# A change to a kernel

A Trainium2 kernel in raw Bass. Each change is traced through the code before it is run; then its result is given, and at the end why.

## The inputs

The reference program's inputs, by name, type and shape:

~~~text
x: float32 [2, 1024, 256]
ctx_1024: float32 [2, 77, 256]
mask_BxS2_bf0: bool [2, 77]
g_xattn: float32 [1]
g_ffn: float32 [1]
L0_xattn_wq: float32 [256, 256]
L0_xattn_bq: float32 [256]
L0_xattn_wk: float32 [256, 256]
L0_xattn_bk: float32 [256]
L0_xattn_wv: float32 [256, 256]
L0_xattn_bv: float32 [256]
L0_xattn_wo: float32 [256, 256]
L0_xattn_bo: float32 [256]
L0_ffn_Wr: float32 [256, 8]
L0_ffn_br: float32 [8]
L0_ffn_ln_g: float32 [256]
L0_ffn_ln_b: float32 [256]
L0_ffn_W1: float32 [8, 256, 1024]
L0_ffn_b1: float32 [8, 1024]
L0_ffn_W2: float32 [8, 1024, 256]
L0_ffn_b2: float32 [8, 256]
~~~

## The kernel

This version passes the check below. Parts that the changes do not touch are left out, as marked.

~~~python
from contextlib import ExitStack
import concourse.bass as bass
from concourse import mybir
F32 = mybir.dt.float32
F32R = mybir.dt.float32r
BF16 = mybir.dt.bfloat16
I32 = mybir.dt.int32
U8 = mybir.dt.uint8
ALU = mybir.AluOpType
ACT = mybir.ActivationFunctionType
AX = mybir.AxisListType
B, S, D = 2, 1024, 256
H, DH = 16, 16
LK = 77
E, F = 8, 1024
T = B * S
NT = T // 128
TPB = NT // B
NS = NT + E - 1
NC = 10
HK = H * LK
PW = 520
NEG = -1.0e30
EPS = 1e-5
ROUND = 1.5 * 2.0 ** 30
CONST_COLS = [
    ("ident", 128), ("bdm", 8), ("causal", LK),
    ("w8", 8), ("w8m", 8), ("k128", 24), ("tri8", 64), ("iota23", NS), ("iota128", 128),
    ("pcol", 1), ("p32", 1), ("t1", NT), ("mhalf", 1),
]
CONST_AT = {}
_at = 0
for _n, _w in CONST_COLS:
    CONST_AT[_n] = (_at, _at + _w)
    _at += _w
CONST_W = _at
def chunk_head(c):
    return min((128 * c) // LK, H - 3)
class Queues:
    def __init__(self, sems):
        self.sems = sems
        self.items = {k: [] for k in sems}
        self.count = {k: 0 for k in sems}
        self.level = 0
        self.only_if = None
    def put(self, eng, fn, *waits, inc=True):
        self.items[eng].append((fn, [w for w in waits if w is not None], inc, self.level, self.only_if))
        if inc:
            self.count[eng] += 1
        return (self.sems[eng], self.count[eng])
    def emit(self, name, eng, goes_on=None, otherwise=None, holds=None, tick=None):
# ... lines 52 to 54 left out
        def run(items):
            for fn, waits, inc, *_ in items:
                need = {}
                for sem, v in waits:
                    if passed.get(id(sem), 0) < v and need.get(id(sem), (None, 0))[1] < v:
                        need[id(sem)] = (sem, v)
                for sem, v in need.values():
                    eng.wait_ge(sem, v)
                    passed[id(sem)] = v
                ins = fn(eng)
                if inc:
                    ins.then_inc(self.sems[name], 1)
        items, at = self.items[name], 0
        while at < len(items):
# ... lines 69 to 72 left out
            end = at
            while end < len(items) and items[end][3:] == (level, only_if):
                end += 1
            if only_if is None:
                run(items[at:end])
            else:
                before = dict(passed)
                with eng.If(holds(only_if)):
# ... lines 81 to 92 left out
def flamingo(nc, x, ctx_in, mask, g_x, g_f, wq, bq, wk, bk, wv, bv, wo, bo,
             Wr, br, ln_g, ln_b, W1, b1, W2, b2, consts, sel, out):
    scratch = nc.dram_tensor("rows_dram", [T, PW], F32, kind="Internal").ap()
    x_rows = x.rearrange("b s d -> (b s) d")
    out_rows = out.rearrange("b s d -> (b s) d")
    with ExitStack() as ctx:
        tiles_only = ExitStack()
        def sb(name, shape, dt=F32, to=ctx):
            return to.enter_context(nc.sbuf_tensor(name, shape, dt))
        def sbt(name, shape, dt=F32):
            return sb(name, shape, dt, tiles_only)
        def sem(name):
            return ctx.enter_context(nc.semaphore(name))
# ... lines 106 to 109 left out
        idxg = sb("idxg", [128, NS], I32)
        idxs = sb("idxs", [128, NS], I32)
# ... lines 112 to 114 left out
        b96 = sb("b96", [128, F + D], BF16)
# ... lines 116 to 130 left out
        VB = sbt("VB", [128, B, NC, 51])
# ... lines 132 to 135 left out
        onesb = sbt("onesb", [128, 128], BF16)
# ... lines 137 to 139 left out
        XX = sbt("XX", [128, 4, 128])
        QT = sbt("QT", [128, 2, 128])
        mx = sbt("mx", [128, 2, H])
        Pb = sbt("Pb", [128, 2, NC * 128])
        PT = sbt("PT", [128, 2, NC, 128])
        rden = sbt("rden", [128, 2, H])
        On = sbt("On", [128, D])
        OT = sbt("OT", [128, 2, 128])
# ... lines 148 to 150 left out
        oh = sbt("oh", [128, NT, E], BF16)
        dsp = xh[:, :, :].rearrange("p n d -> p (n d)")
        bst = xs[:, 0:5, :].rearrange("p t d -> p (t d)")
        at = {"W1": [W1s, 6 * 2048], "W2": [W2s, 6 * 2048]}
        def stage(w, n, parts=128):
            buf, lo = at[w]
            at[w][1] = lo + n
            return buf[0:parts, lo:lo + n]
# ... lines 159 to 168 left out
        KT = stage("W2", 2 * B * LK).rearrange("p (m b k) -> p m b k", m=2, b=B)
        KV = stage("W2", 2 * B * LK).rearrange("p (m b k) -> p m b k", m=2, b=B)
        vnat = stage("W2", B * H * 17, LK).rearrange("p (b h w) -> p b h w", b=B, w=17)
        brow = stage("W2", 128, 8)
        KI = stage("W2", B * LK).rearrange("p (b k) -> p b k", b=B)
        upper = stage("W1", 128)
        def cv(name):
            a, b_ = CONST_AT[name]
            return cst[:, a:b_]
        ident = cv("ident")
        pS = ctx.enter_context(nc.psum_tensor("pS", [128, 4, 512], F32))
        pT = ctx.enter_context(nc.psum_tensor("pT", [128, 2, 512], F32))
        pA = ctx.enter_context(nc.psum_tensor("pA", [128, 512], F32))
        pB = ctx.enter_context(nc.psum_tensor("pB", [128, 512], F32))
        q = Queues({n: sem(f"s_{n}") for n in ("pe", "act", "dve", "pool", "sp")})
        put = q.put
        dsem = {}
        def load(eng, key, dst, src, *waits):
            s = dsem[key] = sem(f"d_{key}")
            put(eng, lambda e: e.dma_start(dst, src).then_inc(s, 16), *waits, inc=False)
            return (s, 16)
        def mm(o, l, r, *waits, start=True, stop=True, inc=True, skip=False):
            return put("pe", lambda e: e.matmul(o, l, r, start=start, stop=stop, skip_group_check=skip),
                       *waits, inc=inc)
        def tr(o, i, *waits, inc=True, idn=None):
            n = i.shape[0]
            idn = ident if idn is None else idn
            return put("pe", lambda e: e.transpose(o, i, idn[0:n, 0:n]), *waits, inc=inc)
        def cp(eng, o, i, *waits):
            if eng == "act":
                return put("act", lambda e: e.activation(o, i, ACT.Copy), *waits)
            return put(eng, lambda e: e.tensor_copy(o, i), *waits)
        def act(o, i, f, *waits, **kw):
            return put("act", lambda e: e.activation(o, i, f, **kw), *waits)
        def ts(eng, o, i, s1, s2, o0, o1, *waits):
            if o1 is None:
                return put(eng, lambda e: e.tensor_scalar(o, i, s1, None, o0), *waits)
            return put(eng, lambda e: e.tensor_scalar(o, i, s1, s2, o0, o1), *waits)
        def tt(eng, o, a, b_, op, *waits):
            return put(eng, lambda e: e.tensor_tensor(o, a, b_, op), *waits)
        def stt(o, a, s, b_, o0, o1, *waits):
            return put("dve", lambda e: e.scalar_tensor_tensor(out=o, in0=a, scalar=s, in1=b_, op0=o0, op1=o1),
                       *waits)
        def red(o, i, op, *waits):
            return put("dve", lambda e: e.tensor_reduce(o, i, AX.X, op), *waits)
        w_nat = {"wq": wq, "wk": wk, "wv": wv, "wo": wo}
        def load_w(eng, n):
            return load(eng, n, wr4[n], w_nat[n].rearrange("(k p) d -> p k d", p=128))
        def load_x(c):
            return load("sp", f"x{c}", xs[:, 4 * c:4 * c + 4, :],
                        x_rows[512 * c:512 * c + 512, :].rearrange("(t p) d -> p t d", p=128))
# ... lines 220 to 224 left out
        for j, (n, a) in enumerate((("bq", bq), ("bk", bk), ("lng", ln_g), ("lnb", ln_b))):
            d_bc[n] = load("sp" if j < 2 else "pool", n, brow[2 * j:2 * j + 2, :], a.rearrange("(k p) -> k p", p=128))
        bqc, bkc, lgc, lbc = (bcol[:, 2 * j:2 * j + 2] for j in range(4))
        d_w["wq"] = load_w("sp", "wq")
        d_x[0] = load_x(0)
        d_cst = load("act", "cst", cst[:, 128:CONST_W], consts[:, 128:CONST_W])
        d_w["wv"] = load_w("sp", "wv")
        d_sel = load("sp", "sel", selv, sel[0:LK, 0:NC * 128])
        d_bm = load("sp", "bm", bmask, sel[:, NC * 128:NC * 179])
        d_w["wo"] = load_w("sp", "wo")
        d_gx = load("pool", "gx", gx[:, 0:1], g_x.partition_broadcast(128))
        d_gf = load("pool", "gf", gx[:, 1:2], g_f.partition_broadcast(128))
        d_bv = load("pool", "bv", bvb, bv.partition_broadcast(128))
        d_bo = load("sp", "bo", bob[:, :], bo.partition_broadcast(128))
        d_br = load("sp", "br", brb[:, :], br.partition_broadcast(128))
        d_wr = load("sp", "wr", wrs[:, :, :], Wr.rearrange("(k p) e -> p k e", p=128))
        for c in range(1, 4):
            d_x[c] = load_x(c)
        d_up = load("sp", "up", upper, sel[:, NC * 179:NC * 179 + 128])
        d_W1, d_W2 = [], []
        def load_expert(e_, *waits):
            d_W1.append(load("sp", f"W1_{e_}", W1s[:, 2048 * e_:2048 * e_ + 2048].rearrange("p (k f) -> p k f", k=2),
                             W1[e_].rearrange("(k p) f -> p k f", p=128), *waits))
            d_W2.append(load("sp", f"W2_{e_}", W2s[:, 2048 * e_:2048 * e_ + 2048].rearrange("p (k f) -> p k f", k=8),
                             W2[e_].rearrange("(k p) f -> p k f", p=128), *waits))
        for e_ in range(6):
            load_expert(e_)
        v2 = valid[:, :, :].rearrange("p b k -> p (b k)")
        t_v = ts("dve", v2, maskr[:, :], -1.0, 1.0, ALU.mult, ALU.add, d_mr)
        nb, nall, aall, nbc, rn, oma = (vm[:, 0:2], vm[:, 2:3], vm[:, 3:4], vm[:, 4:6], vm[:, 6:8], vm[:, 8:9])
        t_nb = red(nb, valid[:, :, :], ALU.add, t_v)
        t = tt("dve", nall, nb[:, 0:1], nb[:, 1:2], ALU.add, t_nb)
        t_a = ts("dve", aall, nall, 0.0, None, ALU.is_equal, None, t)
        t_oma = ts("dve", oma, aall, -NEG, NEG, ALU.mult, ALU.add, t_a)
        t = ts("dve", nbc, nb, 1.0, None, ALU.max, None, t_nb)
        t_rn = put("dve", lambda e: e.reciprocal(rn, nbc), t)
        free = {"A": None, "B": None, "S0": None, "S1": None, "T0": None, "T1": None}
        bank = {"A": pA, "B": pB, "S0": pS[:, 0, :], "S1": pS[:, 2, :], "T0": pT[:, 0, :], "T1": pT[:, 1, :]}
        def w_transposed(n, bk_, eng):
            for k in range(2):
                for m in range(2):
                    t = tr(bank[bk_][:, 256 * k + 128 * m:256 * k + 128 * m + 128],
                           wr4[n][:, m, 128 * k:128 * k + 128], d_w[n], free[bk_], d_id, inc=(k == 1 and m == 1))
            dst, src = wT[n][:, :, :].rearrange("p k d -> p (k d)"), bank[bk_]
            if n == "wo":
                t_wT[n] = ts(eng, dst, src[:, :], tg[:, 0:1], None, ALU.mult, None, t, t_tg)
            else:
                t_wT[n] = cp(eng, dst, src[:, :], t)
            free[bk_] = t_wT[n]
        t_wT = {}
        for b in range(B):
            for k in range(2):
                t = tr(pA[:, 160 * k + LK * b:160 * k + LK * b + LK], ctxs[0:LK, b, 128 * k:128 * k + 128],
                       d_ctx, d_id, inc=(b == B - 1 and k == 1))
        t_ctxT = cp("act", ctxT, pA[:, 0:320].rearrange("p (k n) -> p k n", k=2)[:, :, 0:B * LK], t)
        free["A"] = t_ctxT
        w_transposed("wk", "T0", "act")
        for m in range(2):
            for k in range(2):
                t_kp = mm(pA[:, 160 * m:160 * m + B * LK], wT["wk"][:, k, 128 * m:128 * m + 128], ctxT[:, k, :],
                          t_wT["wk"], t_ctxT, free["A"], start=(k == 0), stop=(k == 1), inc=(m == 1 and k == 1))
        t = tr(pB[:, 0:8], brow, *d_bc.values(), d_id, inc=False)
        for b in range(B):
            t = tr(pB[0:LK, 32 + 32 * b:64 + 32 * b], valid[0:32, b, :], t_v, inc=(b == 1))
        t_bcol = cp("dve", bcol[:, :], pB[:, 0:8], t)
        t_vc = free["B"] = ts(
            "dve", vcol[0:LK, :], pB[0:LK, 32:96].rearrange("p (b n) -> p b n", b=B)[:, :, 0], aall[0:LK, :],
            None, ALU.add, None, t, t_a)
        w_transposed("wq", "T1", "act")
        t_tg = act(tg[:, :], gx[:, :], ACT.Tanh, d_gx, d_gf)
        for m in range(2):
# ... lines 296 to 300 left out
        KVf = KV.rearrange("p m b k -> p m (b k)")
        t = tt("dve", KVf, KT.rearrange("p m b k -> p m (b k)"), v2.unsqueeze(1).broadcast_to([128, 2, B * LK]),
               ALU.mult, t_k)
        t = red(ksum.rearrange("p (m b) -> p m b", m=2), KV, ALU.add, t)
        t_mean = tt("dve", kmean.rearrange("p (m b) -> p m b", m=2), ksum.rearrange("p (m b) -> p m b", m=2),
                    rn.unsqueeze(1).broadcast_to([128, 2, B]), ALU.mult, t, t_rn)
        t_kbd = {}
        def keys(b, m, eng):
            u = stt(KT[:, m, b, :], KI[:, b, :], kmean[:, 2 * m + b:2 * m + b + 1], KV[:, m, b, :], ALU.mult, ALU.add,
                    t_mean, t_inv)
            t_kbd[b, m] = tt(eng, Kbd[:, b, m, :].rearrange("p (j k) -> p j k", j=8),
                             KT[:, m, b, :].unsqueeze(1).broadcast_to([128, 8, LK]),
                             cv("bdm").unsqueeze(2).broadcast_to([128, 8, LK]), ALU.mult, u, d_cst)
        t_bias0 = {}
        def mask_bias(b):
            t = ts("dve", scr[:, 80:157], valid[:, b, :], -1.0, 1.0, ALU.mult, ALU.add, t_v, t_bias0.get(b - 1))
            t = tt("dve", scr[:, 160:160 + LK], scr[:, 80:157], cv("causal"), ALU.max, t, d_cst)
            t_bias0[b] = ts("dve", bias0[:, b, :], scr[:, 160:160 + LK], oma, None, ALU.mult, None, t, t_oma)
        def values():
            w_transposed("wv", "T1", "act")
            for b in range(B):
                for k in range(2):
                    t = mm(pB[0:LK, 256 * b:256 * b + 256], ctxT[:, k, LK * b:LK * b + LK], wT["wv"][:, k, :],
                           t_wT["wv"], t_ctxT, free["B"], start=(k == 0), stop=(k == 1), inc=(b == 1 and k == 1))
            t1 = None
            for b in range(B):
                u = tt("dve", vtmp, pB[0:LK, 256 * b:256 * b + 256], bvb[0:LK, :], ALU.add, t, d_bv, t1)
# ... lines 328 to 344 left out
        def poison():
            t_pz = t_bias0[B - 1]
            for b in range(B):
                seen = scr[:, 0:LK]
                t = stt(seen, cv("causal"), 1.0, valid[:, b, :], ALU.is_lt, ALU.mult, d_cst, t_v, t_pz)
                t = red(cz[:, 2 * b:2 * b + 1], seen, ALU.add, t)
                t_pz = tt("dve", cz[:, 2 * b:2 * b + 1], cz[:, 2 * b:2 * b + 1], aall, ALU.add, t, t_a)
                t_c1 = tt("dve", cz[:, 2 * b + 1:2 * b + 2], nb[:, b:b + 1], aall, ALU.add, t_nb)
            t = put("dve", lambda e: e.reciprocal(cz[:, :], cz[:, :]), t_c1, t_pz)
            return ts("dve", pois[:, :], cz[:, :], 0.0, None, ALU.mult, None, t)
        tok = {}
        mhalf = cv("mhalf")
        rsem = [sem(f"d_row{n}") for n in range(3)]
        def ln1(i):
            j = i % 4
            t = put("dve", lambda e: e.bn_stats(st[:, j, 0:6], xs[:, i, :]), d_x[i // 4])
            t = put("dve", lambda e: e.bn_aggr(mv1[:, j, 0:2], st[:, j, 0:6]), t)
            t = ts("pool", mv1[:, j, 2:3], mv1[:, j, 1:2], EPS, None, ALU.add, None, t)
            tok["r1", i] = tt("pool", mv1[:, j, 3:4], mv1[:, j, 2:3], mhalf, ALU.pow, t, d_cst)
        def ln1b_xh(i):
            j = i % 4
            tok["xh", i] = ts("dve", xh[:, i % 2, :], xs[:, i, :], mv1[:, j, 0:1], mv1[:, j, 3:4], ALU.subtract,
                              ALU.mult, tok["r1", i], tok.get(("xT_pe", i - 2)))
        def ln1b_xb(i):
            tok["xb", i] = tt("pool", xs[:, i, :], xs[:, i, :], bob[:, :], ALU.add, tok["xh", i], t_bo)
        def xx_pe(i, j):
            parts = [(0, i, "xT_pe", xh, ("xh", i))] if i < NT else []
            parts += [(2, j, "xlT_pe", xl, ("xl", j))] if j >= 0 else []
            for at, n, key, src, made in parts:
                for k in range(2):
                    t = tr(pA[:, 128 * (at + k):128 * (at + k) + 128], src[:, n % 2, 128 * k:128 * k + 128], tok[made],
                           free["A"], inc=(k == 1))
                tok[key, n] = t
            lo, hi = 128 * parts[0][0], 128 * parts[-1][0] + 256
            u = cp("act", XX[:, :, :].rearrange("p k n -> p (k n)")[:, lo:hi], pA[:, lo:hi], t,
                   tok.get(("Q_pe", i - 1)), tok.get(("lg_pe", j - 1)))
            tok["xT", i] = tok["xlT", j] = free["A"] = u
        def q_pe(i):
            for m in range(2):
                o = (pA, bank["T0"])[m][:, 0:128]
                for k in range(2):
                    t = mm(o, wT["wq"][:, k, 128 * m:128 * m + 128], XX[:, k, :], tok["xT", i],
                           free["AT"[m] + "0"[0:m]], t_wT["wq"], start=(k == 0), stop=(k == 1), inc=(k == 1))
                tok["Q", i, m] = free["AT"[m] + "0"[0:m]] = act(
                    QT[:, m, :], o, ACT.Identity, t, t_bcol, tok.get(("S_pe", i - 1, m)), bias=bqc[:, m:m + 1])
            tok["Q_pe", i] = t
        def s_pe(i, m):
            b, first = i // TPB, i % TPB == 0
            for n in range(2):
                o = pS[:, 2 * m + n, 0:308]
                t = mm(o, QT[:, m, :], Kbd[:, b, m, 308 * n:308 * n + 308], tok["Q", i, m], free[f"S{m}"], t_kbd[b, m],
                       stop=not first, inc=(n == 1 and not first))
                if first:
                    t = mm(o.rearrange("p (h k) -> p h k", h=4), identb[:, :],
                           bias0[:, b, :].unsqueeze(1).broadcast_to([128, 4, LK]), t_idb, t_bias0[b], start=False,
                           inc=(n == 1))
            tok["S_pe", i, m] = t
        def smax(i, m):
            s4 = pS[:, 2 * m:2 * m + 2, 0:308].rearrange("p n (h k) -> p n h k", h=4)
            mxv = mx[:, i % 2, 8 * m:8 * m + 8].rearrange("p (n h) -> p n h", n=2)
            t = red(mxv, s4, ALU.max, tok["S_pe", i, m])
            p4 = Pb[:, i % 2, 616 * m:616 * m + 616].rearrange("p (n h k) -> p n h k", n=2, h=4)
            t = tt("dve", p4, s4, mxv.unsqueeze(3).broadcast_to([128, 2, 4, LK]), ALU.subtract, t,
                   tok.get(("PT_pe", i - 2)))
            free[f"S{m}"] = t
            tok["Sm", i, m] = t
        def sexp(i, m):
            p2 = Pb[:, i % 2, 616 * m:616 * m + 616]
            tok["P", i, m] = act(p2, p2, ACT.Exp, tok["Sm", i, m], scale=0.25)
        def pt_pe(i, g):
            bk_ = ("T0", "T1", "T0")[g]
            cs = range(4 * g, min(4 * g + 4, NC))
            for c in cs:
                n = min(128, HK - 128 * c)
                last = min(128 * c + 127, HK - 1)
                t = tr(bank[bk_][0:n, 128 * (c - 4 * g):128 * (c - 4 * g) + 128], Pb[:, i % 2, 128 * c:128 * c + n],
                       tok["P", i, 0 if last < 616 else 1], free[bk_], inc=(c == cs[-1]))
            if g == 2:
                tok["PT_pe", i] = t
            w = tok.get(("PV_pe", i - 2))
            if g < 2:
                u = cp("act", PT[:, i % 2, 4 * g:4 * g + 4, :].rearrange("p c n -> p (c n)"), bank[bk_][:, :], t, w)
            else:
                cp("act", PT[:, i % 2, 8, :], bank[bk_][:, 0:128], t, w)
                u = cp("act", PT[0:80, i % 2, 9, :], bank[bk_][0:80, 128:256], t, w)
            tok["PT", i, g] = free[bk_] = u
        def pv_pe(i):
            b = i // TPB
            for c in range(NC):
                n = min(128, HK - 128 * c)
                h0 = chunk_head(c)
                t = mm(pB[:, 17 * h0:17 * h0 + 51], PT[0:n, i % 2, c, :], VB[0:n, b, c, :], tok["PT", i, c // 4],
                       free["B"], t_vb, start=(c == 0), stop=(c == NC - 1), inc=(c == NC - 1), skip=True)
            tok["PV_pe", i] = t
        def norm(i):
            t = tok["PV_pe", i]
            o3 = pB[:, 0:272].rearrange("p (h w) -> p h w", h=H)
            t = ts("dve", rden[:, i % 2, :].unsqueeze(2), o3[:, :, 16:17], 1e-30, None, ALU.max, None, t)
            t = put("dve", lambda e: e.reciprocal(rden[:, i % 2, :], rden[:, i % 2, :]), t)
            tok["On", i] = free["B"] = tt(
                "dve", On[:, :].rearrange("p (h d) -> p h d", h=H), o3[:, :, 0:16],
                rden[:, i % 2, :].unsqueeze(2).broadcast_to([128, H, 16]), ALU.mult, t, tok.get(("OT_pe", i - 1)))
        def ot_pe(i):
            for k in range(2):
                t = tr(pA[:, 128 * k:128 * k + 128], On[:, 128 * k:128 * k + 128], tok["On", i], free["A"],
                       inc=(k == 1))
            tok["OT_pe", i] = t
            tok["OT", i] = free["A"] = cp("act", OT[:, :, :].rearrange("p k n -> p (k n)"), pA[:, 0:256], t,
                                          tok.get(("pr_pe", i - 1)))
        def pr_pe(i):
            for k in range(2):
                t = mm(pB[:, 0:256], OT[:, k, :], wT["wo"][:, k, :], tok["OT", i], free["B"], t_wT["wo"],
                       start=(k == 0), stop=(k == 1), inc=(k == 1))
            tok["pr_pe", i] = t
# ... lines 459 to 475 left out
        def x2row(i):
            b, first = i // TPB, i % TPB == 0
            pc = pois[:, 2 * b + (0 if first else 1):2 * b + (1 if first else 2)]
            tok["px2", i] = act(pay[:, i % 3, 256:512], xs[:, i, :], ACT.Identity, tok["x2", i], t_pois,
                                tok.get(("row", i - 3)), bias=pc)
        def xlrow(i):
            tok["xl", i] = ts("dve", xl[:, i % 2, :], xs[:, i, :], mv2[:, i % 4, 0:1], mv2[:, i % 4, 3:4], ALU.subtract,
                              ALU.mult, tok["rp", i], tok.get(("xlT_pe", i - 2)), tok.get(("z", i - 2)))
        def zrow(i):
            tok["z", i] = act(pay[:, i % 3, 0:256], xl[:, i % 2, :], ACT.Copy, tok["r2", i], tok["xl", i],
                              tok.get(("row", i - 3)), scale=mv2[:, i % 4, 6:7])
        def rt_pe(i):
            o = bank["T1"][:, 0:E]
            for k in range(2):
                t = mm(o, XX[:, 2 + k, :], wrs[:, k, :], tok["xlT", i], free["T1"], d_wr, start=(k == 0),
                       stop=(k == 1), inc=(k == 1))
            tok["lg_pe", i] = t
            tok["lg", i] = free["T1"] = tt("dve", Lg[:, i % 2, 0, :], o, brb[:, :], ALU.add, t, d_br,
                                           tok.get(("gate", i - 2)))
        def router(i):
            L0, L1, L2, L3 = (Lg[:, i % 2, n, :] for n in range(4))
            t = red(L3[:, 0:1], L0, ALU.max, tok["lg", i])
            t = ts("dve", L0, L0, L3[:, 0:1], None, ALU.subtract, None, t)
            tok["L0", i] = t
            t = stt(L2, L0, 0.0, cv("w8"), ALU.is_equal, ALU.mult, t)
            t = red(L3[:, 2:3], L2, ALU.max, t)
            t = stt(L3[:, 3:4], L3[:, 2:3], 8.0, L3[:, 2:3], ALU.is_lt, ALU.mult, t)
            tok["oh", i] = ts("dve", oh[:, i, :], cv("w8m"), L3[:, 3:4], None, ALU.is_equal, None, t)
        def gexp(i):
            tok["ge", i] = act(Lg[:, i % 2, 1, :], Lg[:, i % 2, 0, :], ACT.Exp, tok["L0", i],
                               accum_out=Lg[:, i % 2, 3, 1:2])
        def gate(i):
            L3, p = Lg[:, i % 2, 3, :], pay[:, i % 3, :]
            t = put("dve", lambda e: e.reciprocal(L3[:, 4:5], L3[:, 1:2]), tok["ge", i])
            t = ts("dve", p[:, 512:513], L3[:, 4:5], tg[:, 1:2], None, ALU.mult, None, t, tok.get(("row", i - 3)))
            tok["gate", i] = t
            s = rsem[i % 3]
            put("pool", lambda e: e.dma_start(scratch[128 * i:128 * i + 128, :], p).then_inc(s, 16), t,
                tok["z", i], tok["px2", i], t_pad, inc=False)
            tok["row", i] = (s, 16 * (i // 3 + 1))
        t_idb = cp("pool", identb[:, :], ident, d_id)
        ln1(0)
        keys(0, 0, "dve")
        keys(0, 1, "dve")
        ln1b_xh(0)
        mask_bias(0)
# ... lines 522 to 527 left out
        def bias_rows():
            t = put("pool", lambda e: e.memset(bst, 0.0), tok["px2", 4], tok["xl", 4])
            tok["bst"] = []
            for r in (0, 64, 96):
                tok["bst"] += [load("sp", f"b1_{r}", bst[r:r + E, 0:F], b1, t),
                               load("sp", f"b2_{r}", bst[r:r + E, F:F + D], b2, t)]
        def biases(step, c):
            if not 0 <= c < 5:
                return
            r = (slice(0, 128), slice(64, 128), slice(64, 128), slice(96, 128), slice(96, 128))[step]
            o, i_ = b96[r, D * c:D * c + D], bst[r, D * c:D * c + D]
            if step % 2 == 0:
                tok["b96", c] = cp("act", o, i_, *(tok["bst"] if step == 0 else [tok["b96", c]]))
            else:
                tok["b96", c] = tt("dve", i_, i_, o, ALU.subtract, tok["b96", c])
        for n in range(NT + 3):
            here, prev, att, rtr = n < NT, 0 <= n - 1 < NT, 0 <= n - 2 < NT, 0 <= n - 3 < NT
# ... lines 545 to 553 left out
            if n == 0:
# ... lines 555 to 561 left out
                t_pois = poison()
                t_iob = cp("pool", iotab[:, :], cv("iota128"), d_cst)
                t_one = put("pool", lambda e: e.memset(onesb[:, :], 1.0))
                t_pad = put("pool", lambda e: e.memset(pay[:, :, 513:PW], 0.0))
                t_upb = cp("pool", upperb[:, :], upper, d_up)
            if att:
                pr_pe(n - 2)
# ... lines 569 to 577 left out
                xx_pe(n + 1, n - 3)
            if prev:
                pt_pe(n - 1, 2)
            if n + 2 < NT:
                ln1b_xh(n + 2)
                ln1b_xb(n + 2)
            if att:
                xlrow(n - 2)
            if 0 < n < NT:
                sexp(n, 1)
            if rtr:
                zrow(n - 3)
            if att:
                x2row(n - 2)
            if 0 <= n - 4:
                gexp(n - 4)
            if n == 6:
                bias_rows()
            for step in range(5):
                biases(step, n - 9 - step)
            if prev:
                pv_pe(n - 1)
                norm(n - 1)
            if 0 <= n - 4:
                gate(n - 4)
            if n + 1 < NT:
                q_pe(n + 1)
            if rtr:
                rt_pe(n - 3)
        router(NT - 1)
        gexp(NT - 1)
        gate(NT - 1)
        for e_ in (6, 7):
            load_expert(e_, t_vb, t_upb, t_pois, t_bias0[1], t_kbd[1, 1], t_kbd[0, 1], *t_wT.values())
        t_oh = tok["oh", NT - 1]
        rk = pS[:, 0, 0:128].rearrange("p (i e) -> p i e", e=E)
        cnt = pT[:, 0, 0:E]
        for i in range(NT):
            t = mm(cnt, onesb[:, :], oh[:, i, :], t_oh, t_one, free["T0"], start=(i == 0), stop=(i == NT - 1),
                   inc=(i == NT - 1))
        t_cnt = t
        t = mm(rk, upperb[:, :], oh[:, :, :], t_upb, free["S0"], stop=False, inc=False, skip=True)
        for n in range(1, NT):
            t = mm(rk[:, n:NT, :], onesb[:, :], oh[:, 0:NT - n, :], start=False, stop=(n == NT - 1),
                   inc=(n == NT - 1), skip=True)
        t_rk = t
        last_row = [tok["row", NT - 1 - n] for n in range(3)]
        w0 = Pb[:, 0, :]
        rk3 = w0[:, 320:448].rearrange("p (i e) -> p i e", e=E)
        rank = dsp[:, 80:80 + NT]
        cmpv = w0[:, 0:E * NT].rearrange("p (e k) -> p e k", e=E)
        tiles, ends, base = dsp[:, 0:8], dsp[:, 8:16], dsp[:, 16:24]
        kk = cv("k128")
        t = tt("dve", cmpv, cnt.unsqueeze(2).broadcast_to([128, E, NT]),
               kk[:, 0:NT].unsqueeze(1).broadcast_to([128, E, NT]), ALU.is_gt, t_cnt, tok["PT_pe", NT - 1])
        t = red(tiles, cmpv, ALU.add, t)
        t8 = w0[:, 128:192].rearrange("p (e k) -> p e k", e=E)
        t = tt("dve", t8, tiles.unsqueeze(1).broadcast_to([128, E, E]), cv("tri8").rearrange("p (e k) -> p e k", e=E),
               ALU.mult, t, d_cst)
        t_ends = red(ends, t8, ALU.add, t)
        u = tt("dve", rk3, rk, oh[:, :, :], ALU.mult, t_rk)
        t_rank = red(rank, rk3, ALU.add, u)
        t = tt("dve", base, ends, tiles, ALU.subtract, t_ends)
        t = ts("dve", base, base, 128.0, None, ALU.mult, None, t)
        base3 = w0[:, 192:320].rearrange("p (i e) -> p i e", e=E)
        pos, rr, s128 = dsp[:, 32:48], dsp[:, 48:64], dsp[:, 64:80]
        t = tt("dve", base3, oh[:, :, :], base.unsqueeze(1).broadcast_to([128, NT, E]), ALU.mult, t)
        t = red(pos, base3, ALU.add, t)
        t_pos = tt("dve", pos, pos, rank, ALU.add, t, t_rank)
        t = ts("dve", s128, pos, -63.5, ROUND, ALU.add, ALU.add, t_pos)
        t_s = ts("dve", s128, s128, ROUND, None, ALU.subtract, None, t)
        t_rr = tt("dve", rr, pos, s128, ALU.subtract, t_s)
        ohs = w0[:, 704:704 + NT * NS].rearrange("p (i s) -> p i s", s=NS)
        t_ohs = tt("dve", ohs, s128.unsqueeze(2).broadcast_to([128, NT, NS]),
                   kk[:, 0:NS].unsqueeze(1).broadcast_to([128, NT, NS]), ALU.is_equal, t_s)
        R = XX[:, :, :].rearrange("p b c -> p (b c)").bitcast(BF16)[:, 0:NT * 2 * NS].rearrange(
            "p (i v s) -> p i v s", v=2, s=NS)
        t_R0 = act(R[:, :, 0, :], ohs, ACT.Copy, t_ohs, tok["Q_pe", NT - 1], tok["lg_pe", NT - 1], scale=cv("pcol"))
        t_R1 = tt("pool", R[:, :, 1, :], ohs, cv("t1").unsqueeze(2).broadcast_to([128, NT, NS]), ALU.mult, t_ohs,
                  tok["Q_pe", NT - 1], tok["lg_pe", NT - 1])
        ohr = Pb[:, 1, :].bitcast(BF16)[:, 0:NT * 128].rearrange("p (i r) -> p i r", r=128)
        ids = pT[:, 1, 0:2 * NS]
        for i in range(NT):
            t = ts("dve", ohr[:, i, :], iotab[:, :], rr[:, i:i + 1], None, ALU.is_equal, None, t_rr, t_iob,
                   tok["PT_pe", NT - 1])
            t_ids = mm(ids, ohr[:, i, :], R[:, i, :, :].rearrange("p v s -> p (v s)"), t, t_R0, t_R1, free["T1"],
                       start=(i == 0), stop=(i == NT - 1))
        idf, emp = dsp[:, 160:160 + NS], dsp[:, 192:192 + NS]
        idp = dsp[:, 224:224 + 2 * NS]
        t = cp("dve", idp, ids, t_ids)
        free["T1"] = t
        free["T0"] = t
        t = stt(idf, idp[:, NS:2 * NS], 128.0, idp[:, 0:NS], ALU.mult, ALU.add, t)
        t_ig = ts("dve", idxg[:, :], idf, -128.0, 0.0, ALU.add, ALU.max, t)
        t = ts("dve", emp, idf, 128.0, 8192.0, ALU.is_lt, ALU.mult, t)
        t_is = stt(idxs[:, :], idf, -128.0, emp, ALU.add, ALU.add, t)
        cs = w0[:, 1072:1072 + NS * E].rearrange("p (s e) -> p s e", e=E)
        t = tt("dve", cs, ends.unsqueeze(1).broadcast_to([128, NS, E]),
               cv("iota23").unsqueeze(2).broadcast_to([128, NS, E]), ALU.is_le, t_ends)
        ef = dsp[:, 96:96 + NS]
        t = red(ef, cs, ALU.add, t)
        t_ef = ts("dve", ef, ef, float(E - 1), None, ALU.min, None, t)
        cp("dve", slot_e[:, NS:NS + 1], ends[:, E - 1:E], t_ends)
        put("dve", lambda e: e.tensor_tensor(slot_new[:, 1:NS], ef[:, 1:NS], ef[:, 0:NS - 1], ALU.not_equal), t_ef)
        t_se = cp("dve", slot_e[:, 0:NS], ef, t_ef)
        t_ohe = ts("dve", ohe[:, :], ef, cv("p32"), None, ALU.is_equal, None, t_ef)
        free["S0"], free["S1"] = t_rank, None
        tiles_only.close()
        zin = [sb(f"zin{n}", [128, PW]) for n in range(6)]
        NZ = len(zin)
        yo = sb("yo", [128, 2, D])
        hA = [sb(f"hA{n}", [128, 512]) for n in range(3)]
        znf = sb("znf", [128, D])
        ticks = [sb(f"ticks{n}", [128, 3 * NS]) for n in range(3)]
        hT = [sb(f"hT{n}", [128, F], F32R) for n in range(2)]
# ... lines 693 to 698 left out
        def gather(s):
            put("pool", lambda e: e.indirect_dma_start(
                zin[s % NZ][:, :], None, scratch, bass.IndirectOffsetOnAxis(ap=idxg[:, s:s + 1], axis=0)
            ).then_inc(gsem[s % NZ], 16), t_ig, *last_row, tok.get(("y", s - NZ)), tok.get(("zT_pe", s - NZ)),
                tok["S_pe", NT - 1, 1], inc=False)
            tok["g", s] = (gsem[s % NZ], 16 * (s // NZ + 1))
        tiles_done = [tok["px2", NT - 1], tok["xl", NT - 1], tok["z", NT - 1], tok["xlT_pe", NT - 1], tok["pr_pe", NT - 1],
                      tok["PV_pe", NT - 1], tok["OT_pe", NT - 1], tok["lg_pe", NT - 1], tok["xb", NT - 1], t_ids, t_ohe,
                      t_is, t_se, *(tok["b96", c] for c in range(5))]
        def zT_pe(s):
            for k in range(2):
                t = tr(pA[:, 128 * k:128 * k + 128], zin[s % NZ][:, 128 * k:128 * k + 128], tok["g", s], free["A"],
                       inc=(k == 1))
            tok["zT_pe", s] = t
            for k in range(2):
                u = act(znf[:, 128 * k:128 * k + 128], pA[:, 128 * k:128 * k + 128], ACT.Identity, t,
                        tok.get(("zl", s - 1)), t_ids, scale=lgc[:, k:k + 1], bias=lbc[:, k:k + 1])
            free["A"] = u
            hi, lo = (v[:, :] for v in zn[s % 2])
            t = cp("pool", hi, znf[:, :], u, tok.get(("h_pe", s - 2, 1)), t_ids)
            tok["zl", s] = tt("pool", lo, znf[:, :], hi, ALU.subtract, t)
        def reg(name, s):
            def ld(e):
                regs[name, s] = e.value_load(slot_e[0:1, s:s + 1], min_val=0, max_val=E - 1)
                if s:
                    regs[name, s, "new"] = e.value_load(slot_new[0:1, s:s + 1], min_val=0, max_val=1)
            put(name, ld, t_se, inc=False)
        def high_low(s, n, W, at, w, hi, lo, low_by, first, *waits):
            done = tiles_done if s == 0 else []
            def src(name):
                return W[:, bass.ds(regs[name, s] * 2048 + at, w)]
            t = put("act", lambda e: e.activation(hi, src("act"), ACT.Copy), *waits, *done, *(first if s == 0 else []))
            return put(low_by, lambda e: e.tensor_tensor(lo, src(low_by), hi, ALU.subtract), t, *waits, *done,
                       *(first if s == 0 else []))
        def split_W1(s, n):
            if n == 0:
                for name in ("act", "dve", "pool"):
                    reg(name, s)
            q.only_if = s or None
            for k in range(2):
                tok["W1", s, n, k] = high_low(s, n, W1s, 1024 * k + 512 * n, 512, W1p[0][k][n][:, :], W1p[1][k][n][:, :],
                                              "pool" if n == k == 1 else "dve", d_W1, tok.get(("h_pe", s - 1, n)))
            q.only_if = None
        def split_W2(s):
            q.only_if = s or None
            for c in range(8):
                tok["W2", s, c] = high_low(s, c, W2s, 256 * c, 256, W2p[0][c][:, :], W2p[1][c][:, :], "dve", d_W2,
                                           tok.get(("y_pe", s - 1, c // 4)))
            q.only_if = None
        def h_pe(s, n):
            o = pS[:, 2 * (s % 2) + n, :]
            mm(o, ohe[:, s:s + 1].broadcast_to([128, 128]), b96[:, 512 * n:512 * n + 512], t_ohe, tok["b96", 4],
               free[f"h{s % 2}{n}"], stop=False, inc=False)
            for k in range(2):
                for a, b_ in ((0, 0), (0, 1), (1, 0)):
                    t = mm(o, zn[s % 2][a][:, 128 * k:128 * k + 128], W1p[b_][k][n][:, :], tok["zl", s],
                           tok["W1", s, n, k], start=False, stop=(k == 1 and a == 1), inc=(k == 1 and a == 1))
            tok["h_pe", s, n] = t
        def h_relu(s, n):
            o, w = pS[:, 2 * (s % 2) + n, :], hA[(2 * s + n) % 3][:, :]
            was = tok.get(("hT_pe", (2 * s + n - 3) // 2, (2 * s + n - 3) % 2))
            if n == 0:
                u = act(w, o, ACT.Relu, tok["h_pe", s, n], was, t_ids)
            else:
                u = ts("dve", w, o, 0.0, None, ALU.max, None, tok["h_pe", s, n], was, t_ids)
            tok["h", s, n] = free[f"h{s % 2}{n}"] = u
        def hT_pe(s, n):
            bk_ = f"T{n}"
            for c in range(4):
                t = tr(bank[bk_][:, 128 * c:128 * c + 128], hA[(2 * s + n) % 3][:, 128 * c:128 * c + 128],
                       tok["h", s, n], free[bk_], inc=(c == 3))
            tok["hT_pe", s, n] = t
            hi, lo = (v[:, 512 * n:512 * n + 512] for v in hT)
            u = tok["hTh", s, n] = cp("act", hi, bank[bk_], t, tok.get(("y_pe", s - 1, n)), t_ids)
            tok["hT", s, n] = free[bk_] = tt("dve", lo, bank[bk_], hi, ALU.subtract, u)
        def y_pe(s):
            o = pB[:, 0:256]
            mm(o, ohe[:, s:s + 1].broadcast_to([128, 128]), b96[:, F:F + D], t_ohe, free["B"], stop=False, inc=False)
            for g in range(2):
                for parts in (((0, 0), (0, 1)), ((1, 0),)):
                    for c in range(4 * g, 4 * g + 4):
                        for a, b_ in parts:
                            t = mm(o, hT[a][:, 128 * c:128 * c + 128], W2p[b_][c][:, :],
                                   tok["hT" if a else "hTh", s, g], tok["W2", s, c], start=False,
                                   stop=(c == 7 and a == 1), inc=(c % 4 == 3 and a == 1))
                tok["y_pe", s, g] = t
            zi = zin[s % NZ]
            tok["y", s] = free["B"] = stt(yo[:, s % 2, :], o, zi[:, 512:513], zi[:, 256:512], ALU.mult, ALU.add, t,
                                          tok.get(("o", s - 2)))
            put("pool", lambda e: e.indirect_dma_start(
                out_rows, bass.IndirectOffsetOnAxis(ap=idxs[:, s:s + 1], axis=0), yo[:, s % 2, :], None,
                bounds_check=T - 1, oob_is_err=False).then_inc(osem[s % 2], 16), tok["y", s], t_is, inc=False)
            tok["o", s] = (osem[s % 2], 16 * (s // 2 + 1))
        for n in range(2):
            free[f"h0{n}"], free[f"h1{n}"] = free["S0"], free["S1"]
        for s in range(4):
            gather(s)
        split_W1(0, 0)
        zT_pe(0)
        split_W1(0, 1)
        h_pe(0, 0)
        h_pe(0, 1)
        h_relu(0, 0)
        h_relu(0, 1)
        split_W1(1, 0)
        zT_pe(1)
        split_W1(1, 1)
        used = {}
        def load_used(name):
            def ld(e):
                used[name] = e.value_load(slot_e[0:1, NS:NS + 1], min_val=NT, max_val=NS)
            return ld
        for name in ("pe", "act", "dve", "pool"):
            put(name, load_used(name), t_se, inc=False)
        for s in range(NS):
            q.level = max(0, s - NT + 1)
            if s + 1 < NS:
                h_pe(s + 1, 0)
            split_W2(s)
            hT_pe(s, 0)
            if s + 2 < NS:
                zT_pe(s + 2)
                split_W1(s + 2, 0)
            if s + 1 < NS:
                h_pe(s + 1, 1)
            hT_pe(s, 1)
            if s + 1 < NS:
# ... lines 826 to 833 left out
        def goes_on(name):
            return lambda n: used[name] > NT + n - 1
        def no_more(e, n):
            for s in (NT + n - 3, NT + n - 2):
                e.wait_ge(*tok["o", s])
            for s in range(NT + n - 1, min(NT + n + 3, NS)):
                e.wait_ge(*tok["g", s])
        def holds(name):
            return lambda s: regs[name, s, "new"] > 0
        def tick_act(e, n):
            return e.activation(ticks[0][0:1, n:n + 1], cst[0:1, 0:1], ACT.Copy)
        def tick_dve(e, n):
            return e.memset(ticks[1][0:1, n:n + 1], 0.0)
        def tick_pool(e, n):
            return e.memset(ticks[2][:, n:n + 1], 0.0)
        block = ctx.enter_context(nc.Block())
        @block.sync
        def _(e):
            q.emit("sp", e)
        @block.gpsimd
        def _(e):
            q.emit("pool", e, goes_on("pool"), no_more, holds("pool"), tick_pool)
        @block.scalar
        def _(e):
            q.emit("act", e, goes_on("act"), None, holds("act"), tick_act)
        @block.vector
        def _(e):
            q.emit("dve", e, goes_on("dve"), None, holds("dve"), tick_dve)
        @block.tensor
        def _(e):
            q.emit("pe", e, goes_on("pe"))
def constants():
    import numpy as np
    c = np.zeros((128, CONST_W), np.float32)
    p = np.arange(128)
    def put(name, v):
        a, b_ = CONST_AT[name]
        c[:, a:b_] = v
    put("ident", np.eye(128))
    put("bdm", (p[:, None] // 16) == np.arange(8)[None, :])
    bm = np.zeros((128, NC, 3, 17))
    sel = np.zeros((128, NC * 179 + 128), np.float32)
    for ch in range(NC):
        for r in range(128):
            row = 128 * ch + r
            if row < HK:
                bm[r, ch, row // LK - chunk_head(ch), :] = 1
                sel[row % LK, row] = 1
    sel[:, NC * 128:NC * 179] = bm.reshape(128, -1)
    sel[:, NC * 179:] = p[:, None] < p[None, :]
    put("causal", np.arange(LK)[None, :] > p[:, None])
    put("w8", 8 - np.arange(8)[None, :])
    put("w8m", (8 - np.arange(8)[None, :]) % 8)
    put("k128", 128 * np.arange(24)[None, :])
    put("tri8", (np.arange(8)[None, :] <= np.arange(8)[:, None]).reshape(1, 64))
    put("iota23", np.arange(NS)[None, :])
    put("iota128", p[None, :])
    put("pcol", p[:, None])
    put("p32", np.where((p % 32 < 8) & (p // 32 != 1), p % 32, -1)[:, None])
    put("t1", 1 + np.arange(NT)[None, :])
    put("mhalf", -0.5)
    return c, sel
_INS = ["x", "ctx_1024", "mask_BxS2_bf0", "g_xattn", "g_ffn", "L0_xattn_wq", "L0_xattn_bq", "L0_xattn_wk",
        "L0_xattn_bk", "L0_xattn_wv", "L0_xattn_bv", "L0_xattn_wo", "L0_xattn_bo", "L0_ffn_Wr", "L0_ffn_br",
        "L0_ffn_ln_g", "L0_ffn_ln_b", "L0_ffn_W1", "L0_ffn_b1", "L0_ffn_W2", "L0_ffn_b2"]
def kernel(**inputs):
    import numpy as _np
    import concourse.bacc as _bacc
    from concourse import mybir as _mybir
    from concourse.bass_utils import run_bass_kernel_spmd as _run
    nc = _bacc.Bacc("TRN2", target_bir_lowering=False, num_devices=1)
    arrays, args = {}, []
    named = [(n, _np.ascontiguousarray(inputs[n])) for n in _INS]
    named += list(zip(("consts", "sel"), constants()))
    for name, a in named:
        arrays[f"in_{name}_dram"] = a
        args.append(nc.dram_tensor(f"in_{name}_dram", a.shape, _mybir.dt.from_np(a.dtype), kind="ExternalInput").ap())
    args.append(nc.dram_tensor("out_0_dram", (B, S, D), F32, kind="ExternalOutput").ap())
# ... lines 912 to 915 left out
~~~

## The check

Each version is built for the chip and then run in the instruction-level simulator with its race detector on. The run must end, and the outputs must be finite and agree with the reference within bounds. A version can fail by a data race, a semaphore race, a deadlock, NaN or inf, wrong values, a read of memory that it has not written, or a refusal by the build. The simulator fills memory that was never written with NaN and refuses most reads of bytes that still belong to an earlier tile. The race detector takes semaphore waits and drains, with what follows from them, as order. Queue order serves between TensorE's matmuls and transposes, except in the row-tile case below; on another engine it does not order a compute instruction's write after an earlier compute instruction's read, whatever the distance. It also counts as data races, when nothing orders them, two engines on one PSUM bank and 32-partition quadrant, reads included; two matmuls from different row tiles of one tiling mode into one bank and quadrant; and two Pool instructions in which different Q7 cores both read or both write the same 16 partitions, the cores being counted from each operand's start partition. A wait on an engine's compute instruction covers its earlier compute instructions. Most reads of SBUF or PSUM bytes last written under another tensor's name are refused, padding included.

## Change 1, to the kernel above

~~~diff
--- before.py
+++ after.py
@@ -22,10 +22,11 @@
 PW = 520
 NEG = -1.0e30
 EPS = 1e-5
+WARM = 9
 ROUND = 1.5 * 2.0 ** 30
 CONST_COLS = [
     ("ident", 128), ("bdm", 8), ("causal", LK),
-    ("w8", 8), ("w8m", 8), ("k128", 24), ("tri8", 64), ("iota23", NS), ("iota128", 128),
+    ("e8", 8), ("tri128", 64), ("k128", 24), ("tri8", 64), ("iota23", NS), ("iota128", 128),
     ("pcol", 1), ("p32", 1), ("t1", NT), ("mhalf", 1),
 ]
 CONST_AT = {}
@@ -247,7 +248,7 @@
                              W1[e_].rearrange("(k p) f -> p k f", p=128), *waits))
             d_W2.append(load("sp", f"W2_{e_}", W2s[:, 2048 * e_:2048 * e_ + 2048].rearrange("p (k f) -> p k f", k=8),
                              W2[e_].rearrange("(k p) f -> p k f", p=128), *waits))
-        for e_ in range(6):
+        for e_ in range(3):
             load_expert(e_)
         v2 = valid[:, :, :].rearrange("p b k -> p (b k)")
         t_v = ts("dve", v2, maskr[:, :], -1.0, 1.0, ALU.mult, ALU.add, d_mr)
@@ -494,13 +495,11 @@
                                            tok.get(("gate", i - 2)))
         def router(i):
             L0, L1, L2, L3 = (Lg[:, i % 2, n, :] for n in range(4))
-            t = red(L3[:, 0:1], L0, ALU.max, tok["lg", i])
-            t = ts("dve", L0, L0, L3[:, 0:1], None, ALU.subtract, None, t)
-            tok["L0", i] = t
-            t = stt(L2, L0, 0.0, cv("w8"), ALU.is_equal, ALU.mult, t)
-            t = red(L3[:, 2:3], L2, ALU.max, t)
-            t = stt(L3[:, 3:4], L3[:, 2:3], 8.0, L3[:, 2:3], ALU.is_lt, ALU.mult, t)
-            tok["oh", i] = ts("dve", oh[:, i, :], cv("w8m"), L3[:, 3:4], None, ALU.is_equal, None, t)
+            t_m = red(L3[:, 0:1], L0, ALU.max, tok["lg", i])
+            t = stt(L2, L0, L3[:, 0:1], cv("e8"), ALU.is_lt, ALU.max, t_m)
+            t = red(L3[:, 2:3], L2, ALU.min, t)
+            tok["oh", i] = ts("dve", oh[:, i, :], cv("e8"), L3[:, 2:3], None, ALU.is_equal, None, t)
+            tok["L0", i] = ts("dve", L0, L0, L3[:, 0:1], None, ALU.subtract, None, t_m, t)
         def gexp(i):
             tok["ge", i] = act(Lg[:, i % 2, 1, :], Lg[:, i % 2, 0, :], ACT.Exp, tok["L0", i],
                                accum_out=Lg[:, i % 2, 3, 1:2])
@@ -593,8 +592,10 @@
                 gexp(n - 4)
             if n == 6:
                 bias_rows()
+                for e_ in (3, 4, 5):
+                    load_expert(e_)
             for step in range(5):
-                biases(step, n - 9 - step)
+                biases(step, n - 8 - step)
             if prev:
                 pv_pe(n - 1)
                 norm(n - 1)
@@ -632,13 +633,12 @@
                kk[:, 0:NT].unsqueeze(1).broadcast_to([128, E, NT]), ALU.is_gt, t_cnt, tok["PT_pe", NT - 1])
         t = red(tiles, cmpv, ALU.add, t)
         t8 = w0[:, 128:192].rearrange("p (e k) -> p e k", e=E)
-        t = tt("dve", t8, tiles.unsqueeze(1).broadcast_to([128, E, E]), cv("tri8").rearrange("p (e k) -> p e k", e=E),
-               ALU.mult, t, d_cst)
-        t_ends = red(ends, t8, ALU.add, t)
+        tiles_by = tiles.unsqueeze(1).broadcast_to([128, E, E])
         u = tt("dve", rk3, rk, oh[:, :, :], ALU.mult, t_rk)
+        t_tiles = t
+        t = tt("dve", t8, tiles_by, cv("tri128").rearrange("p (e k) -> p e k", e=E), ALU.mult, t, d_cst)
         t_rank = red(rank, rk3, ALU.add, u)
-        t = tt("dve", base, ends, tiles, ALU.subtract, t_ends)
-        t = ts("dve", base, base, 128.0, None, ALU.mult, None, t)
+        t = red(base, t8, ALU.add, t)
         base3 = w0[:, 192:320].rearrange("p (i e) -> p i e", e=E)
         pos, rr, s128 = dsp[:, 32:48], dsp[:, 48:64], dsp[:, 64:80]
         t = tt("dve", base3, oh[:, :, :], base.unsqueeze(1).broadcast_to([128, NT, E]), ALU.mult, t)
@@ -656,21 +656,22 @@
         t_R1 = tt("pool", R[:, :, 1, :], ohs, cv("t1").unsqueeze(2).broadcast_to([128, NT, NS]), ALU.mult, t_ohs,
                   tok["Q_pe", NT - 1], tok["lg_pe", NT - 1])
         ohr = Pb[:, 1, :].bitcast(BF16)[:, 0:NT * 128].rearrange("p (i r) -> p i r", r=128)
-        ids = pT[:, 1, 0:2 * NS]
+        ids = pT[:, 1, 0:NS]
         for i in range(NT):
             t = ts("dve", ohr[:, i, :], iotab[:, :], rr[:, i:i + 1], None, ALU.is_equal, None, t_rr, t_iob,
                    tok["PT_pe", NT - 1])
-            t_ids = mm(ids, ohr[:, i, :], R[:, i, :, :].rearrange("p v s -> p (v s)"), t, t_R0, t_R1, free["T1"],
-                       start=(i == 0), stop=(i == NT - 1))
-        idf, emp = dsp[:, 160:160 + NS], dsp[:, 192:192 + NS]
-        idp = dsp[:, 224:224 + 2 * NS]
-        t = cp("dve", idp, ids, t_ids)
-        free["T1"] = t
-        free["T0"] = t
-        t = stt(idf, idp[:, NS:2 * NS], 128.0, idp[:, 0:NS], ALU.mult, ALU.add, t)
-        t_ig = ts("dve", idxg[:, :], idf, -128.0, 0.0, ALU.add, ALU.max, t)
-        t = ts("dve", emp, idf, 128.0, 8192.0, ALU.is_lt, ALU.mult, t)
-        t_is = stt(idxs[:, :], idf, -128.0, emp, ALU.add, ALU.add, t)
+            for v in range(2):
+                t_ids = mm(ids, ohr[:, i, :], R[:, i, v, :], t, t_R0, t_R1, free["T1"], start=(i == 0 and v == 0),
+                           stop=(i == NT - 1 and v == 1))
+        for n in range(WARM):
+            mm(pS[:, 2, :], b96[:, 0:128], b96[:, 0:512], tok["b96", 4], tok["S_pe", NT - 1, 1], free["S1"],
+               inc=(n == WARM - 1))
+        emp = dsp[:, 192:192 + NS]
+        t_ig = ts("dve", idxg[:, :], ids, -128.0, 0.0, ALU.add, ALU.max, t_ids)
+        t = ts("dve", emp, ids, 128.0, 8192.0, ALU.is_lt, ALU.mult, t_ids)
+        t_is = free["T0"] = free["T1"] = stt(idxs[:, :], ids, -128.0, emp, ALU.add, ALU.add, t)
+        t = tt("dve", t8, tiles_by, cv("tri8").rearrange("p (e k) -> p e k", e=E), ALU.mult, t_tiles, t_s)
+        t_ends = red(ends, t8, ALU.add, t)
         cs = w0[:, 1072:1072 + NS * E].rearrange("p (s e) -> p s e", e=E)
         t = tt("dve", cs, ends.unsqueeze(1).broadcast_to([128, NS, E]),
                cv("iota23").unsqueeze(2).broadcast_to([128, NS, E]), ALU.is_le, t_ends)
@@ -715,8 +716,9 @@
                         tok.get(("zl", s - 1)), t_ids, scale=lgc[:, k:k + 1], bias=lbc[:, k:k + 1])
             free["A"] = u
             hi, lo = (v[:, :] for v in zn[s % 2])
-            t = cp("pool", hi, znf[:, :], u, tok.get(("h_pe", s - 2, 1)), t_ids)
-            tok["zl", s] = tt("pool", lo, znf[:, :], hi, ALU.subtract, t)
+            by = ("act", "dve") if s < 2 else ("pool", "pool")
+            t = cp(by[0], hi, znf[:, :], u, tok.get(("h_pe", s - 2, 1)), t_ids)
+            tok["zl", s] = tt(by[1], lo, znf[:, :], hi, ALU.subtract, t)
         def reg(name, s):
             def ld(e):
                 regs[name, s] = e.value_load(slot_e[0:1, s:s + 1], min_val=0, max_val=E - 1)
@@ -797,11 +799,11 @@
         zT_pe(0)
         split_W1(0, 1)
         h_pe(0, 0)
+        zT_pe(1)
         h_pe(0, 1)
         h_relu(0, 0)
         h_relu(0, 1)
         split_W1(1, 0)
-        zT_pe(1)
         split_W1(1, 1)
         used = {}
         def load_used(name):
@@ -882,15 +884,15 @@
     sel[:, NC * 128:NC * 179] = bm.reshape(128, -1)
     sel[:, NC * 179:] = p[:, None] < p[None, :]
     put("causal", np.arange(LK)[None, :] > p[:, None])
-    put("w8", 8 - np.arange(8)[None, :])
-    put("w8m", (8 - np.arange(8)[None, :]) % 8)
+    put("e8", np.arange(8)[None, :] / 8)
+    put("tri128", 128 * (np.arange(8)[None, :] < np.arange(8)[:, None]).reshape(1, 64))
     put("k128", 128 * np.arange(24)[None, :])
     put("tri8", (np.arange(8)[None, :] <= np.arange(8)[:, None]).reshape(1, 64))
     put("iota23", np.arange(NS)[None, :])
     put("iota128", p[None, :])
     put("pcol", p[:, None])
     put("p32", np.where((p % 32 < 8) & (p // 32 != 1), p % 32, -1)[:, None])
-    put("t1", 1 + np.arange(NT)[None, :])
+    put("t1", 128 * (1 + np.arange(NT))[None, :])
     put("mhalf", -0.5)
     return c, sel
 _INS = ["x", "ctx_1024", "mask_BxS2_bf0", "g_xattn", "g_ffn", "L0_xattn_wq", "L0_xattn_bq", "L0_xattn_wk",
~~~

### Trace

1. The hunks, in order.
 - Constants: `WARM = 9`; `w8`, `w8m` (8+8 columns) become `e8` (8), `tri128` (64).
 - Loads: experts 0..2 early, 3..5 at `n == 6` on sp, into columns 2048·e of W1s and W2s.
 - `router`: new one-hot logic in Lg and oh.
 - `biases`: index `n - 8 - step`, on b96 and bst.
 - Slot arithmetic: `base` from `tri128`; `t8` made again and `ends` made later.
 - `ids`: NS columns of pT bank 1, two matmuls per i, read directly by DVE; nine warm matmuls into `pS[:, 2, :]`.
 - `zT_pe`: engines act/dve for s < 2; `zT_pe(1)` moves before `h_pe(0, 1)`.
 - `constants()`: `e8`, `tri128`, `t1` times 128.

2. Constants. cst grows by 64+8-16 = 56 columns, 224 bytes per partition; the growth is small and the total cannot be formed. `CONST_AT` and `CONST_W` are computed, so the load still covers every column. No printed line names `w8` or `w8m`.

3. Expert loads. Do experts 3..5 hit staged data? `at = {"W1": [W1s, 6 * 2048], ...}` starts staging at column 12288, while expert 5 ends at 12288 exclusive. No overlap. sp issues them after the bias loads, which wait for the Pool memset, which waits for `px2` and `xl` of tile 4. Neither needs an expert. `d_W1` is a list built 0..7, passed whole as `first`, so the first splits wait for all eight whichever time they were issued. Each key keeps its own semaphore at 16.

4. Router values. For a non-maximum, `L0 < max` gives 1, and max with e8 ≤ 0.875 gives 1. For a maximum, 0 max j/8 gives j/8. The minimum is the smallest tied index over 8, and `e8 == min` marks one column. The values j/8 are exact.

5. Router order. The subtract now rewrites L0 in place after the comparison. Does it race the `stt` read? It waits on `t_m, t`, where t is the `red` min that itself waited for the `stt`; assigning `tok["oh", i]` does not rebind t. Closed. `gexp` waits for `tok["L0", i]`. For tile i+2, `lg` waits `tok["gate", i]`, which waits `ge`, hence the subtract; this same chain passes the dve `oh` instruction. L2, L3[0] and L3[2] are rewritten only behind it.

6. Biases. At n=8 step 0 takes c=0, and `tok["bst"]` was set at n=6. At n=12, steps 0..4 take c=4..0. Step 4 of c=4 comes at n=16, inside `range(NT + 3)`, last n = 18. Each step waits for its own column's previous token. bst is xs tiles 0..4, whose last users are behind the memset. The final token is an act copy, later than those of c=0..3.

7. `base`. `tri128[e,k]` is 128 where k < e, so the reduction gives 128 times the exclusive sum, formerly 128·(ends-tiles). The chain is `t8` waits t (tiles), `red(base, ...)` waits `t8`, `base3` waits base. The `rk3` product writes w0 320..447 and waits `t_rk`, a PE instruction later than `PT_pe` of tile 15, so those transposes have finished reading. t8 is w0 128..191; cmpv ends at 128, base3 starts at 192.

8. Second `t8`. It waits `t_tiles, t_s`. Does t_s lie behind the red that read the first t8? base → base3 → pos → `t_pos` → s128 → `t_s`, all dve with waits, so yes. `ends` is first read by `cs` and the slot_e copy, both waiting `t_ends`. No earlier line reads `ends` any longer.

9. `ids` numbers. R v=0 holds p, v=1 holds 128(1+i), at most 2048: 128 times an integer up to 16, exact in BF16. The sum reaches 2175, exact in fp32. `start=(i == 0 and v == 0)` clears the bank's bits once; v=1 of i=0 then adds, as the Trainium skill's PSUM page states for a matmul without `first_mm` on set bits. An empty slot stays 0: gather index max(-128, 0)=0, scatter index -128+8192=8064, above T-1. A used slot gives 128i+p in both. R[:, i, 1, :] starts at an odd element, which is a multiple of the 2-byte element, so legal.

10. Reading `ids` in PSUM. The three dve reads wait `t_ids` or a dve instruction after it. The `stt` has one PSUM tensor and one SBUF tensor, `emp`, within the one-PSUM-input rule. `free["T0"] = free["T1"]` is the last reader, and a wait on it covers the earlier two plus the cnt read. The later T0/T1 transposes therefore stay off those banks.

11. Warm matmuls. BF16 [128,128] against [128,512] into one full bank. Who wrote b96 columns 0..511? Bias columns 0 and 1, all 128 rows, covered by `tok["b96", 4]`. Bank 2 of pS was last read by `smax(15, 1)`, and `free["S1"]` at that point still holds that token; it becomes None only later. `rk` is bank 0. The next user of bank 2, `h_pe(1, 0)`, is TensorE with a fresh start, so queue order serves and nothing reads the warm result.

12. Released tiles. DVE writes t8 and ends after `t_ig`, while gathers wait only `t_ig` and older tokens. Could a gather land on them? The preceding version already touched w0 (`cs`) and dsp (`ef`, emp) after t_ig, but at other offsets: t8 is bytes 512..767 of Pb, cs bytes 4288 on. The four early gathers fill 4·2080 = 8320 bytes from the region's start. Printed tiles before Pb sum to 4080+256+2048+1024+128 = 7536 bytes, with further declarations left out, so the address cannot be fixed from print. The gather's wait on the last `S_pe`, the reader of Kbd (2·2·616·4 = 9856 bytes), points to zin lying over Kbd. A small residual risk stays here.

13. `zT_pe` on act/dve. The act copy into `zn` at s=0 follows `split_W1(0, 0)`'s act instruction, which waits all `tiles_done`, including `t_se` and `t_ohe`. The dve subtract likewise follows dve lows with those waits. znf at s=1 waits `zl` 0, which waited for the act copy, so both readers are finished. At s=2 Pool overwrites zn[0] after `h_pe(0, 1)`, which had waited `zl` 0. znf at s=2 waits `zl` 1. Act Copy with a rounding output is the form `hT` uses.

14. Reordering. PE: zT 0, h(0,0), zT 1, h(0,1). zT 1 needs gather 1 and `free["A"]` from act's zT 0 reads. Act: split(0,0), zT 0, split(0,1), zT 1, relu(0,0). `h_pe(0, 0)` needs `zl` 0 and W1(0,k,0), all ahead of those. No cycle. The conditional runs of `split_W1(1, 0)` and `(1, 1)` now merge on act and dve; the act group waits for h(0,0) and h(0,1), issued without needing it. The register loads come before the merged run. The other branch of emit is left out.

15. Weighing. No fault follows from the printed lines. The riskiest new access is the late `t8`/`ends` write beside the early gathers, with the warm write to pS bank 2 next; `free["S1"]` closes the latter, and the former rests on layout indicated by the `S_pe` wait. The forecast is a pass, the residue being that layout and the unseen emit branch.

Verdict before the run: it passes the check (chance of passing: 86 in 100).

### Result

The version passed the check.

## Why change 1 passed

A near version failed with a data race:

~~~text
RaceCondition: Single-core race (core 0)
WRITE(W1p100) without proper synchronization with prior op READ(onesb) which is PE instruction #730, but this WRITE is only synchronized with PE instructions through #721.
Prior Instruction I-9879 :  PE Matmult out=[dt.float32@pS_set+1024:[[2048, 128], [1, 512]]] in=[dt.bfloat16@b96_set:[[1280, 128], [1, 512]], dt.bfloat16@onesb_set:[[128, 128], [1, 128]]] start_tensor_calc=True stop_tensor_calc=True tile_size=(128, 128) tile_position=(0, 0)  update:S[s_pe]++1
[cut]
~~~

From that version to this one:

~~~diff
--- before.py
+++ after.py
@@ -665,5 +665,6 @@
                            stop=(i == NT - 1 and v == 1))
         for n in range(WARM):
-            mm(pS[:, 2, :], onesb[:, :], b96[:, 0:512], tok["b96", 0], tok["S_pe", NT - 1, 1], free["S1"], inc=(n == WARM - 1))
+            mm(pS[:, 2, :], b96[:, 0:128], b96[:, 0:512], tok["b96", 4], tok["S_pe", NT - 1, 1], free["S1"],
+               inc=(n == WARM - 1))
         emp = dsp[:, 192:192 + NS]
         t_ig = ts("dve", idxg[:, :], ids, -128.0, 0.0, ALU.add, ALU.max, t_ids)
~~~

The riskiest place is the last read of a tile whose bytes are given away. The warm matmuls are queued on TensorE after `t_ids`, and `tiles_only.close()` then frees every `sbt` tile for new names. `tiles_done`, which the first weight splits wait for, contains `t_ids` but no warm-matmul token.

The passing code reads only `b96` there. It is made by `sb("b96", ...)` in `ctx`, so its bytes are not handed on.

The near version used `onesb[:, :]`, an `sbt` tile. Its message names the write of `W1p100` against the read of `onesb` by PE instruction #730, with order only through #721. The gap is nine, which equals `WARM = 9`, so #721 is likely the last `t_ids` matmul. The rule comes from the check: a compute instruction's write after another engine's compute read needs a semaphore wait or a drain, or what follows from them.

The change of wait from `tok["b96", 0]` to `tok["b96", 4]` is likely not what mattered. TensorE has already waited for `t_R0`, an act instruction queued after the b96 copies.

The output bank is safe too. `tok["S_pe", NT - 1, 1]` and `free["S1"]` order it after `smax`, and the next user, `h_pe(1, 0)`, is TensorE with a fresh start.

On a chip. No chip run of this version is shown, and a pass in the simulator leaves that open.

The trace in hindsight. The forecast was right. Step 11 decided the warm matmuls by checking who wrote `b96` and who uses bank 2. It did not ask whether the operand outlives `tiles_only.close()`, the point the near version shows.

Step 14 is false in "now merge on act and dve". Only act newly merges. The old `zT_pe(1)` put no dve instruction between the two splits, so dve was already merged.

Step 12's "zin lying over Kbd" was a guess at a layout that is not printed. The pass settles, for this build in the simulator, that the late `t8` and `ends` writes do not race with the gathers. It also settles step 14's doubt about the left-out part of `emit` for this run.

To carry over. When a change adds reads after the last token in a reuse wait list, check each operand's allocation scope: a tile freed before the next phase, where its bytes are reused, needs its new last reader, a later compute instruction of that reader's engine, or an instruction that waited for one of these, in that list, or other order that follows from waits and drains, while one that stays allocated is not given away by the close.
